# Prologue of the GpSimd gather/scatter pipeline, the handover from filling to the steady loop, in the GNN residual-layernorm kernel

A Trainium2 kernel in raw Bass, reviewed for correctness before it was run.

## The reference

~~~python
import numpy as np
import jax
import jax.numpy as jnp
def _softmax(x, axis=-1):
    return jax.nn.softmax(x, axis=axis)
def _gelu(x):
    return jax.nn.gelu(x, approximate=True)
def _silu(x):
    return jax.nn.silu(x)
def _sigmoid(x):
    return jax.nn.sigmoid(x)
def _layernorm(x, axis=-1, eps=1e-05):
    m = jnp.mean(x, axis=axis, keepdims=True)
    v = jnp.var(x, axis=axis, keepdims=True)
    return (x - m) / jnp.sqrt(v + eps)
def _scatter_add(tgt, idx, src, axis=0):
    return tgt.at[idx].add(src)
def _segment_sum(src, seg, n):
    return jax.ops.segment_sum(src, seg, n)
kernel_name = 'mk_gnn_resnorm_d1_gnn_r64_162c45'
def setup_inputs(seed: int=0):
    np.random.seed(seed)
    _w = jnp.asarray
    def _rec_inputs():
        import jax
        import jax.numpy as jnp
        _gk = jax.random.key(seed)
        x = -0.0003713 + 1 * jax.random.normal(jax.random.fold_in(_gk, 1), (100000, 128), jnp.float32)
        src = jax.random.randint(jax.random.fold_in(_gk, 2), (50000,), 0, 100000, jnp.int32)
        dst = jax.random.randint(jax.random.fold_in(_gk, 3), (50000,), 0, 100000, jnp.int32)
        _o = jnp.argsort(dst, stable=True)
        src = src[_o]
        dst = dst[_o]
        edge_weight = jax.random.uniform(jax.random.fold_in(_gk, 12), (50000,), jnp.float32, 0.0, 1)
        return (x, src, dst, edge_weight)
    x, src, dst, edge_weight = _rec_inputs()
    def _L0_gnn_setup():
        import jax, jax.numpy as jnp
        import numpy as np
        N = 100000
        E = 12500
        D = 128
        key = jax.random.key(seed)
        ks = jax.random.split(key, 12)
        s = lambda fan_in: 1.0 / np.sqrt(fan_in)
        return {'h': jax.random.normal(ks[0], (N, D), dtype=jnp.float32), 'w': jax.random.uniform(ks[1], (E,), dtype=jnp.float32), 'src': jax.random.randint(ks[2], (E,), 0, N, dtype=jnp.int32), 'dst': jax.random.randint(ks[3], (E,), 0, N, dtype=jnp.int32), 'W1': jax.random.uniform(ks[4], (2 * D + 1, D), jnp.float32, -s(2 * D + 1), s(2 * D + 1)), 'b1': jnp.zeros((D,), jnp.float32), 'W2': jax.random.uniform(ks[5], (D, D), jnp.float32, -s(D), s(D)), 'b2': jnp.zeros((D,), jnp.float32), 'U1': jax.random.uniform(ks[6], (2 * D, D), jnp.float32, -s(2 * D), s(2 * D)), 'c1': jnp.zeros((D,), jnp.float32), 'U2': jax.random.uniform(ks[7], (D, D), jnp.float32, -s(D), s(D)), 'c2': jnp.zeros((D,), jnp.float32)}
    _L0_gnn_all = _L0_gnn_setup()
    _L0_gnn_in = {k: v for k, v in _L0_gnn_all.items() if k in ('W1', 'b1', 'W2', 'b2', 'U1', 'c1', 'U2', 'c2')}
    del _L0_gnn_all
    return {'x': x, 'src': src, 'dst': dst, 'edge_weight': edge_weight, 'L0_gnn_W1': _L0_gnn_in['W1'], 'L0_gnn_b1': _L0_gnn_in['b1'], 'L0_gnn_W2': _L0_gnn_in['W2'], 'L0_gnn_b2': _L0_gnn_in['b2'], 'L0_gnn_U1': _L0_gnn_in['U1'], 'L0_gnn_c1': _L0_gnn_in['c1'], 'L0_gnn_U2': _L0_gnn_in['U2'], 'L0_gnn_c2': _L0_gnn_in['c2']}
def reference(x, src, dst, edge_weight, L0_gnn_W1, L0_gnn_b1, L0_gnn_W2, L0_gnn_b2, L0_gnn_U1, L0_gnn_c1, L0_gnn_U2, L0_gnn_c2):
    import jax
    import jax.numpy as jnp
    def _L0_gnn_ref(h, w, src, dst, W1, b1, W2, b2, U1, c1, U2, c2):
        import jax, jax.numpy as jnp
        import numpy as np
        N = 100000
        E = 12500
        D = 128
        n = h.shape[0]
        msg_in = jnp.concatenate([h[src], h[dst], w[:, None]], axis=1)
        msg = jax.nn.relu(msg_in @ W1 + b1) @ W2 + b2
        agg = jax.ops.segment_max(msg, dst, num_segments=n)
        deg = jax.ops.segment_sum(jnp.ones((dst.shape[0],), jnp.int32), dst, num_segments=n)
        agg = jnp.where((deg > 0)[:, None], agg, jnp.zeros((), h.dtype))
        upd_in = jnp.concatenate([h, agg], axis=1)
        return jax.nn.relu(upd_in @ U1 + c1) @ U2 + c2
    x = _layernorm(x + _L0_gnn_ref(x, edge_weight, src, dst, L0_gnn_W1, L0_gnn_b1, L0_gnn_W2, L0_gnn_b2, L0_gnn_U1, L0_gnn_c1, L0_gnn_U2, L0_gnn_c2), axis=-1)
    return x
_drawn_inputs = setup_inputs
def setup_inputs(seed=0):
    import zlib
    import numpy as np
    out = dict(_drawn_inputs(seed))
    spreads = {'L0_gnn_b1': (0.0, 2.0),
     'L0_gnn_b2': (0.0, 0.725),
     'L0_gnn_c1': (0.0, 0.1),
     'L0_gnn_c2': (0.0, 0.1)}
    factors = {'edge_weight': 48.452, 'L0_gnn_W1': 2.964}
    for name, (base, spread) in spreads.items():
        noise = np.random.default_rng([zlib.crc32(name.encode()), seed]).standard_normal(out[name].shape)
        drawn = base * np.exp(spread * noise) if base else spread * noise
        out[name] = jnp.asarray(drawn.astype(out[name].dtype))
    for name, factor in factors.items():
        out[name] = (out[name] * factor).astype(out[name].dtype)
    return out
~~~

## The kernel before

This version passed the check below.

~~~python
import numpy as np
import concourse.bass as bass
from concourse import mybir
from contextlib import ExitStack
P = 128
def build(nc, x, src, dst, edge_weight, W1, b1, W2, b2, U1, c1, U2, c2, out):
    f32, bf16, i32 = mybir.dt.float32, mybir.dt.bfloat16, mybir.dt.int32
    ALU, ACT = mybir.AluOpType, mybir.ActivationFunctionType
    ds = bass.ds
    N, D = x.shape
    E = src.shape[0]
    assert D == P
    EB = 512
    G = EB // P
    STEPS = -(-E // EB)
    NB = 2 * EB
    assert -(-N // NB) == STEPS
    RING = 4
    LONG = 8
    LAG = LONG - 1
    AHEAD = 1
    LEFT = STEPS % LONG
    ROUNDS = STEPS // LONG
    PE_ROUNDS = STEPS // RING
    assert LONG == 2 * RING and 1 <= LEFT < RING
    CH = -(-E // (P * P))
    EP = CH * P * P
    FULL = E // P
    REST = E - FULL * P
    CF = FULL // P
    RF = FULL - CF * P
    SKIP = 1 << 20
    NEG = -3.0e38
    EPS = 1e-5
    with ExitStack() as ctx:
        def sb(name, shape, dt=f32):
            return ctx.enter_context(nc.sbuf_tensor(name, shape, dt))
        def sem(name):
            return ctx.enter_context(nc.semaphore(name))
        mask_d = nc.dram_tensor("mask_d", (EP + 1,), bf16).ap()
        wpart_d = nc.dram_tensor("wpart_d", (CH * P, 3, 3, P), bf16).ap()
        part_d = nc.dram_tensor("part_d", (3, 2, D), bf16).ap()
        src_d, dst_d = (nc.dram_tensor(n, (E, 1), i32).ap() for n in ("src_d", "dst_d"))
        w_d = nc.dram_tensor("w_d", (E, 1), i32).ap()
        last_d = nc.dram_tensor("last_d", (STEPS, P, G * D), f32).ap()
        w1a, w1b, w2 = sb("w1a", [P, D]), sb("w1b", [P, D]), sb("w2", [P, D])
        u1a, u1b, u2 = sb("u1a", [P, D]), sb("u1b", [P, D]), sb("u2", [P, D])
        b1c, b2c, c1c, c1e, eps = (sb(n, [P, 1]) for n in ("b1c", "b2c", "c1c", "c1e", "eps"))
        eps2 = sb("eps2", [P, 1])
        mask0 = sb("mask0", [1, 1], bf16)
        ident = sb("ident", [P, P])
        row2 = sb("row2", [1, 2, D])
        part2 = sb("part2", [1, 3, 2, D], bf16)
        wc9 = sb("wc9", [P, D], bf16)
        c23 = sb("c23", [P, G * D], bf16)
        ones = sb("ones", [P, P], bf16)
        ints = sb("ints", [P, 3, CH, P], i32)
        wrow = sb("wrow", [P, CH, P])
        srcf, dstf, lastf, nowf, latef = (sb(n, [P, CH * P]) for n in ("srcf", "dstf", "lastf", "nowf", "latef"))
        limit = sb("limit", [P, CH * P], i32)
        flagp = sb("flagp", [P, 2])
        ones1 = sb("ones1", [P, 1])
        flags = sb("flags", [1, 2], i32)
        maskr = sb("maskr", [P, CH, P], bf16)
        wp = sb("wp", [P, CH, 3, P], bf16)
        src_t, dst_t, now_t, late_t = (sb(n, [P, CH * P], i32) for n in ("src_t", "dst_t", "now_t", "late_t"))
        CW = E // 16
        assert CW * 16 == E
        chunk = sb("chunk", [P, CW], i32)
        chunk_pos = sb("chunk_pos", [P, CW])
        before = sb("before", [P, CW])
        place = sb("place", [P, CH * P])
        place_i = sb("place_i", [P, CH * P], i32)
        count = sb("count", [P, CH * P])
        rank = sb("rank", [P, CH * P])
        moved = sb("moved", [P, 4], i32)
        gi = sb("gi", [P, RING, 2, G], i32)
        si = sb("si", [P, LONG, G], i32)
        li = sb("li", [P, RING, G], i32)
        xs = sb("xs", [P, RING, G, D])
        xd = sb("xd", [P, RING, G, D])
        mk = sb("mk", [P, RING, EB], bf16)
        w9 = sb("w9", [P, RING, EB], bf16)
        xn = sb("xn", [P, RING, 2 * G, D])
        on = sb("on", [P, RING, 2 * G, D])
        oe = sb("oe", [P, LONG, G, D])
        rs = sb("rs", [P, RING, G, D])
        xsT, xdT, h1, h2 = (sb(n, [P, EB]) for n in ("xsT", "xdT", "h1", "h2"))
        agg = sb("agg", [P, 2, EB])
        xnT = sb("xnT", [P, 2, EB])
        hn = sb("hn", [P, 2, EB])
        stats = sb("stats", [P, 3, G, 6])
        mv = sb("mv", [P, 3, G, 2])
        std = sb("std", [P, 3, G])
        rstd = sb("rstd", [P, 3, G])
        def bank(name):
            return ctx.enter_context(nc.psum_tensor(name, [P, EB], f32))
        pXs = bank("pXs")
        pXdH = bank("pXdH")
        pMU = bank("pMU")
        pZe = bank("pZe")
        pXn = bank("pXn")
        pHn = bank("pHn")
        pZn = [bank("pZn0"), bank("pZn1")]
        padded = sem("padded")
        consts_ok = sem("consts_ok")
        zeroed = sem("zeroed")
        ident_ok = sem("ident_ok")
        weights_in = sem("weights_in")
        rows_in = sem("rows_in")
        dst_in = sem("dst_in")
        edges_in = sem("edges_in")
        chain = sem("chain")
        sort_chain = sem("sort_chain")
        indices_ok = sem("indices_ok")
        scratch_ok = sem("scratch_ok")
        parts_ok = sem("parts_ok")
        parts_out = sem("parts_out")
        parts_in = sem("parts_in")
        scratch_out = sem("scratch_out")
        tables_T = sem("tables_T")
        b2u_done = sem("b2u_done")
        tables_ok = sem("tables_ok")
        c1e_ok = sem("c1e_ok")
        xn_in = [sem(f"xn_in{k}") for k in range(RING)]
        aux_in = [sem(f"aux_in{k}") for k in range(RING)]
        gathered = [sem(f"gathered{k}") for k in range(RING)]
        on_out = [sem(f"on_out{k}") for k in range(RING)]
        oe_out = [sem(f"oe_out{k}") for k in range(LONG)]
        gi_ok = sem("gi_ok")
        si_ok = sem("si_ok")
        li_ok = sem("li_ok")
        e_xT = sem("e_xT")
        e_h1 = sem("e_h1")
        e_msg = sem("e_msg")
        e_h2 = sem("e_h2")
        e_z = sem("e_z")
        n_xT = sem("n_xT")
        n_h = sem("n_h")
        n_z = sem("n_z")
        xsT_ok, xdT_ok = sem("xsT_ok"), sem("xdT_ok")
        h1_ok, h2_ok = sem("h1_ok"), sem("h2_ok")
        xnT_ok, hn_ok = sem("xnT_ok"), sem("hn_ok")
        agg_ok = sem("agg_ok")
        added = sem("added")
        stat_ok = sem("stat_ok")
        var_ok = sem("var_ok")
        std_ok = sem("std_ok")
        rstd_ok = sem("rstd_ok")
        norm_ok = sem("norm_ok")
        scattered = [sem(f"scattered{k}") for k in range(LONG)]
        rs_in = [sem(f"rs_in{k}") for k in range(RING)]
        late_out = [sem(f"late_out{k}") for k in range(RING)]
        iota_ok = sem("iota_ok")
        flag_in = sem("flag_in")
        flag_sum = sem("flag_sum")
        flag_ok = sem("flag_ok")
        chunk_free = sem("chunk_free")
        chunk_in = sem("chunk_in")
        compared = sem("compared")
        counted = sem("counted")
        moved_free = sem("moved_free")
        moved_ok = sem("moved_ok")
        moved_out = sem("moved_out")
        sorted_in = sem("sorted_in")
        NW = 10
        block = ctx.enter_context(nc.Block())
        @block.sync
        def _(sp):
            cr = "(c r l) -> r c l"
            def load_list(t, a, n, done):
                sp.dma_start(t[:, 0:CF, :], a[0:CF * P * P].rearrange(cr, r=P, l=P)).then_inc(done, 16)
                sp.dma_start(t[0:RF, CF, :], a[CF * P * P:FULL * P].rearrange("(r l) -> r l", l=P)).then_inc(done, 16)
                sp.dma_start(t[RF:RF + 1, CF, 0:n - FULL * P], a[FULL * P:n].rearrange("(r l) -> r l", r=1)
                             ).then_inc(done, 16)
            def load_edges(src, dst, weight, dst_done, done):
                load_list(ints[:, 1], dst, E, dst_done)
                load_list(ints[:, 2], dst[1:E], E - 1, dst_done)
                load_list(ints[:, 0], src, E, done)
                load_list(wrow[:, :, :].bitcast(i32), weight, E, done)
            sp.wait_ge(padded, 1)
            load_edges(src, dst, edge_weight.bitcast(i32), dst_in, edges_in)
            sp.dma_start(row2[0:1, 0, :], W1[2 * D:2 * D + 1, :]).then_inc(rows_in, 16)
            sp.dma_start(row2[0:1, 1, :], c2.rearrange("(a d) -> a d", a=1)).then_inc(rows_in, 16)
            for t, a in ((w1a, W1[0:D, :]), (w1b, W1[D:2 * D, :]), (u1a, U1[0:D, :]), (w2, W2[:, :]),
                         (u2, U2[:, :]), (u1b, U1[D:2 * D, :])):
                sp.dma_start(t[:, :], a).then_inc(weights_in, 16)
            for t, a in ((b1c, b1), (b2c, b2), (c1c, c1), (c1e, c1)):
                sp.dma_start(t[:, :], a.rearrange("(d a) -> d a", a=1)).then_inc(weights_in, 16)
            sp.wait_ge(flag_ok, 1)
            unsorted = sp.value_load(flags[0:1, 0:1])
            with sp.If(unsorted > 0):
                with sp.Fori(0, E // CW) as c:
                    sp.wait_ge(chunk_free, c + 1)
                    sp.dma_start(chunk[:, :], dst[ds(c * CW, CW)].rearrange("(a e) -> a e", a=1)
                                 .broadcast_to([P, CW])).then_inc(chunk_in, 16)
                sp.wait_ge(moved_out, 16 * 3 * CH * P)
                load_edges(*(t.rearrange("e a -> (e a)") for t in (src_d, dst_d, w_d)), sorted_in, sorted_in)
            def node_load(i, u):
                k, step, turn = u % RING, LONG * i + u, 2 * i + u // RING
                first = step * NB
                if isinstance(i, int):
                    first = min(first, N - NB)
                if not isinstance(i, int) or turn > 0:
                    sp.wait_ge(added, 3 * (step - RING) + 2)
                sp.dma_start(xn[:, k], x[ds(first, NB), :].rearrange("(p g) d -> p g d", p=P)
                             ).then_inc(xn_in[k], 16)
            def aux_load(i, u):
                k, step, turn = u % RING, LONG * i + u, 2 * i + u // RING
                if not isinstance(i, int) or turn > 0:
                    sp.wait_ge(agg_ok, step - RING + 1)
                sp.dma_start(mk[:, k], mask_d[ds(step * EB, EB)].rearrange("(a e) -> a e", a=1)
                             .broadcast_to([P, EB])).then_inc(aux_in[k], 16)
                sp.dma_start(w9[0:9, k].rearrange("q (t l) -> q t l", l=P),
                             wpart_d[ds(step * G, G)].rearrange("t c a l -> (c a) t l")).then_inc(aux_in[k], 16)
            def stores(i, u):
                k, step = u % RING, LONG * i + u
                sp.wait_ge(norm_ok, 3 * step + 2)
                p0 = (step * NB - (N - NB)) // (2 * G) if isinstance(i, int) and (step + 1) * NB > N else 0
                sp.dma_start(out[ds(step * NB, NB - p0 * 2 * G), :].rearrange("(p g) d -> p g d", g=2 * G),
                             on[p0:P, k]).then_inc(on_out[k], 16)
                with sp.If(late > 0):
                    sp.wait_ge(norm_ok, 3 * step + 3)
                    sp.dma_start(last_d[ds(step, 1)].rearrange("a p f -> (a p) f"),
                                 oe[:, u].rearrange("p g d -> p (g d)")).then_inc(oe_out[u], 16)
                with sp.Else():
                    sp.sem_inc(oe_out[u], 16)
            assert (STEPS * NB - N) % (2 * G) == 0
            node_load(0, 0)
            node_load(0, 1)
            sp.wait_ge(zeroed, 1)
            sp.wait_ge(parts_ok, 1)
            sp.dma_start(part_d.rearrange("(o c) k d -> o (c k d)", o=1),
                         part2[0:1].rearrange("p c k d -> p (c k d)")).then_inc(parts_out, 16)
            sp.wait_ge(parts_out, 16)
            for c in range(3):
                sp.dma_start(wc9[3 * c:3 * c + 3, :],
                             part_d[c, 0:1, :].broadcast_to([3, D])).then_inc(parts_in, 16)
            sp.dma_start(c23[0:3, :].rearrange("c (g d) -> c g d", g=G),
                         part_d[:, 1:2, :].broadcast_to([3, G, D])).then_inc(parts_in, 16)
            sp.wait_ge(scratch_out, 16 * 5)
            aux_load(0, 0)
            aux_load(0, 1)
            sp.wait_ge(flag_ok, 2)
            late = sp.value_load(flags[0:1, 1:2])
            def step_of(i, u):
                j, v = i + (u + 2) // LONG, (u + 2) % LONG
                if not isinstance(i, int) or LONG * j + v < STEPS:
                    node_load(j, v)
                    aux_load(j, v)
                stores(i, u)
            for u in range(LONG):
                step_of(0, u)
            with sp.Fori(1, ROUNDS - 1) as i:
                for u in range(LONG):
                    step_of(i, u)
            for u in range(LONG):
                step_of(ROUNDS - 1, u)
            for u in range(LEFT):
                step_of(ROUNDS, u)
            for j in range(LONG):
                sp.wait_ge(oe_out[j], 16 * (ROUNDS + (j < LEFT)))
                sp.wait_ge(scattered[j], 16 * G * (ROUNDS + (j < LEFT)))
            def row_load(i, u):
                if not isinstance(i, int) or i > 0:
                    sp.wait_ge(late_out[u], 16 * G * i)
                sp.dma_start(rs[:, u].rearrange("p g d -> p (g d)"),
                             last_d[ds(RING * i + u, 1)].rearrange("a p f -> (a p) f")).then_inc(rs_in[u], 16)
            with sp.If(late > 0):
                for u in range(RING):
                    row_load(0, u)
                with sp.Fori(1, STEPS // RING) as i:
                    for u in range(RING):
                        row_load(i, u)
                for u in range(STEPS % RING):
                    row_load(STEPS // RING, u)
                for j in range(RING):
                    sp.wait_ge(late_out[j], 16 * G * (STEPS // RING + (j < STEPS % RING)))
        @block.gpsimd
        def _(pool):
            pool.memset(ident[:, :], 0.0).then_inc(ident_ok, 1)
            pool.memset(wc9[:, :], 0.0)
            pool.memset(c23[:, :], 0.0)
            pool.memset(w9[:, :, :], 0.0).then_inc(zeroed, 1)
            pool.wait_ge(ident_ok, 1)
            pool.affine_select(out=ident[:, :], in_=ident[:, :], compare_op=ALU.not_equal, fill=1.0, base=0,
                               pattern=[[-1, P]], channel_multiplier=1).then_inc(ident_ok, 1)
            for c in range(CH):
                last = pool.iota(limit[:, c * P:(c + 1) * P], pattern=[[0, P]],
                          base=(c * P + 1) * (NB // G) + AHEAD * NB, channel_multiplier=NB // G)
            last.then_inc(iota_ok, 1)
            pool.wait_ge(flag_ok, 1)
            unsorted = pool.value_load(flags[0:1, 0:1])
            with pool.If(unsorted > 0):
                for c in range(CH):
                    pool.iota(place_i[:, c * P:(c + 1) * P], pattern=[[1, P]], base=c * P * P,
                              channel_multiplier=P)
                pool.iota(chunk[:, :], pattern=[[1, CW]], base=0, channel_multiplier=0).then_inc(iota_ok, 1)
                pool.sem_inc(moved_free, 1)
                with pool.Fori(0, CH * P) as c:
                    pool.wait_ge(moved_ok, c + 1)
                    pool.nop(nofuse=True)
                    for k, t in ((1, src_d), (2, dst_d), (3, w_d)):
                        pool.indirect_dma_start(t[:, :], bass.IndirectOffsetOnAxis(ap=moved[:, 0:1], axis=0),
                                                moved[:, k:k + 1], None, bounds_check=E - 1, oob_is_err=False
                                                ).then_inc(moved_out, 16)
                    pool.wait_ge(moved_out, (c + 1) * 48)
                    pool.nop(nofuse=True)
                    pool.sem_inc(moved_free, 1)
            def gathers(i, u):
                k, step, turn = u % RING, LONG * i + u, 2 * i + u // RING
                reused = not isinstance(i, int) or turn > 0
                pool.wait_ge(gi_ok, step + 1)
                if reused:
                    pool.wait_ge(e_xT, step - RING + 1)
                pool.nop(nofuse=True)
                for j in range(G):
                    pool.indirect_dma_start(xs[:, k, j, :], None, x[:, :],
                                            bass.IndirectOffsetOnAxis(ap=gi[:, k, 0, j:j + 1], axis=0)
                                            ).then_inc(gathered[k], 16)
                if reused:
                    pool.wait_ge(added, 3 * (step - RING) + 3)
                    pool.nop(nofuse=True)
                for j in range(G):
                    pool.indirect_dma_start(xd[:, k, j, :], None, x[:, :],
                                            bass.IndirectOffsetOnAxis(ap=gi[:, k, 1, j:j + 1], axis=0)
                                            ).then_inc(gathered[k], 16)
            def scatters(i, u):
                step = LONG * i + u
                pool.wait_ge(si_ok, step + 1)
                pool.wait_ge(norm_ok, 3 * step + 3)
                if not isinstance(i, int) or step + AHEAD < STEPS:
                    pool.wait_ge(on_out[(u + AHEAD) % RING], 16 * (2 * i + (u + AHEAD) // RING + 1))
                pool.nop(nofuse=True)
                for j in range(G):
                    pool.indirect_dma_start(out[:, :], bass.IndirectOffsetOnAxis(ap=si[:, u, j:j + 1], axis=0),
                                            oe[:, u, j, :], None, bounds_check=N - 1, oob_is_err=False
                                            ).then_inc(scattered[u], 16)
            for u in range(LAG):
                gathers(0, u)
            for j in range(AHEAD):
                pool.wait_ge(on_out[j], 16)
            gathers(0, LAG)
            scatters(0, 0)
            with pool.Fori(1, ROUNDS) as i:
                for u in range(LONG):
                    gathers(i, u)
                    scatters(i - (u < LAG), (u - LAG) % LONG)
            for u in range(LEFT):
                gathers(ROUNDS, u)
                scatters(ROUNDS - 1, (u - LAG) % LONG)
            for step in range(STEPS - LAG, STEPS):
                scatters(step // LONG, step % LONG)
            for j in range(LONG):
                pool.wait_ge(scattered[j], 16 * G * (ROUNDS + (j < LEFT)))
            def late_scatters(i, u):
                pool.wait_ge(li_ok, RING * i + u + 1)
                pool.wait_ge(rs_in[u], 16 * (i + 1))
                pool.nop(nofuse=True)
                for j in range(G):
                    pool.indirect_dma_start(out[:, :], bass.IndirectOffsetOnAxis(ap=li[:, u, j:j + 1], axis=0),
                                            rs[:, u, j, :], None, bounds_check=N - 1, oob_is_err=False
                                            ).then_inc(late_out[u], 16)
            pool.wait_ge(flag_ok, 2)
            late = pool.value_load(flags[0:1, 1:2])
            with pool.If(late > 0):
                with pool.Fori(0, STEPS // RING) as i:
                    for u in range(RING):
                        late_scatters(i, u)
                for u in range(STEPS % RING):
                    late_scatters(STEPS // RING, u)
                for j in range(RING):
                    pool.wait_ge(late_out[j], 16 * G * (STEPS // RING + (j < STEPS % RING)))
        @block.tensor
        def _(pe):
            def flag_count(k):
                pe.wait_ge(flag_in, k + 1)
                nc.tensor.matmul(pHn[0:1, k:k + 1], flagp[:, k:k + 1], ones1[:, :], start=True, stop=True
                                 ).then_inc(flag_sum, 1)
            def turn_tables(k, pair):
                pe.wait_ge(indices_ok, k + 1)
                for bk, t in pair:
                    for c in range(CH):
                        nc.tensor.transpose(bk[:, c * P:(c + 1) * P], t[:, c * P:(c + 1) * P], ident[:, :]
                                            ).then_inc(tables_T, 1)
            pe.wait_ge(consts_ok, 1)
            flag_count(0)
            pe.wait_ge(ident_ok, 2)
            turn_tables(0, ((pXs, srcf), (pXdH, dstf)))
            flag_count(1)
            turn_tables(1, ((pMU, nowf), (pXn, latef)))
            pe.wait_ge(weights_in, 16 * NW)
            nc.tensor.matmul(pZe[:, 0:1], u1b[:, :], b2c[:, :], start=True, stop=True).then_inc(b2u_done, 1)
            pe.wait_ge(tables_ok, 4)
            pe.wait_ge(flag_ok, 2)
            def transpose_edges(i, u):
                pe.wait_ge(gathered[u], 16 * 2 * G * (i + 1))
                for bk, t in ((pXs, xs), (pXdH, xd)):
                    for j in range(G):
                        last = nc.tensor.transpose(bk[:, j * P:(j + 1) * P], t[:, u, j, :], ident[:, :])
                last.then_inc(e_xT, 1)
            def transpose_nodes(i, u, b):
                if b == 0:
                    pe.wait_ge(xn_in[u], 16 * (i + 1))
                else:
                    pe.wait_ge(xnT_ok, 2 * (RING * i + u) + 1)
                for j in range(G):
                    last = nc.tensor.transpose(pXn[:, j * P:(j + 1) * P], xn[:, u, b * G + j, :], ident[:, :])
                last.then_inc(n_xT, 1)
            def message_hidden(i, u):
                step = RING * i + u
                pe.wait_ge(aux_in[u], 32 * (i + 1))
                pe.wait_ge(xsT_ok, step + 1)
                pe.wait_ge(xdT_ok, step + 1)
                nc.tensor.matmul(pXdH[:, :], wc9[:, :], w9[:, u, :], start=True, stop=False)
                nc.tensor.matmul(pXdH[:, :], w1a[:, :], xsT[:, :], start=False, stop=False)
                nc.tensor.matmul(pXdH[:, :], w1b[:, :], xdT[:, :], start=False, stop=True).then_inc(e_h1, 1)
            def messages(i, u):
                pe.wait_ge(h1_ok, RING * i + u + 1)
                nc.tensor.matmul(pMU[:, :], w2[:, :], h1[:, :], start=True, stop=True).then_inc(e_msg, 1)
            def update_hidden(i, u):
                pe.wait_ge(agg_ok, RING * i + u + 1)
                nc.tensor.matmul(pMU[:, :], u1a[:, :], xdT[:, :], start=True, stop=False)
                nc.tensor.matmul(pMU[:, :], u1b[:, :], agg[:, u % 2, :], start=False, stop=True).then_inc(e_h2, 1)
            def updates(bk, hT, done):
                nc.tensor.matmul(bk[:, :], ones[:, :], c23[:, :], start=True, stop=False)
                for j in range(G):
                    last = nc.tensor.matmul(bk[:, j * P:(j + 1) * P], hT[:, j * P:(j + 1) * P], u2[:, :],
                                            start=False, stop=(j == G - 1))
                last.then_inc(done, 1)
            def node_hidden(i, u, b):
                pe.wait_ge(xnT_ok, 2 * (RING * i + u) + b + 1)
                nc.tensor.matmul(pHn[:, :], u1a[:, :], xnT[:, b, :], start=True, stop=True).then_inc(n_h, 1)
            def node_updates(i, u, b, first):
                step = RING * i + u
                pe.wait_ge(hn_ok, 2 * step + b + 1)
                if not first:
                    pe.wait_ge(added, 3 * (step - 1) + b + 1)
                updates(pZn[b], hn[:, b, :], n_z)
            def edge_updates(i, u, first):
                step = RING * i + u
                pe.wait_ge(h2_ok, step + 1)
                if not first:
                    pe.wait_ge(added, 3 * (step - 1) + 3)
                updates(pZe, h2[:, :], e_z)
            def step_of(i, u, first=False, last=False):
                j, v = i + (u + 1) // RING, (u + 1) % RING
                message_hidden(i, u)
                transpose_nodes(i, u, 1)
                node_hidden(i, u, 0)
                messages(i, u)
                node_updates(i, u, 0, first)
                node_hidden(i, u, 1)
                update_hidden(i, u)
                node_updates(i, u, 1, first)
                if not last:
                    transpose_edges(j, v)
                    transpose_nodes(j, v, 0)
                edge_updates(i, u, first)
            pe.wait_ge(c1e_ok, 1)
            pe.wait_ge(parts_in, 16 * 4)
            transpose_edges(0, 0)
            transpose_nodes(0, 0, 0)
            for u in range(RING):
                step_of(0, u, first=(u == 0))
            with pe.Fori(1, PE_ROUNDS) as i:
                for u in range(RING):
                    step_of(i, u)
            for u in range(LEFT):
                step_of(PE_ROUNDS, u, last=(u == LEFT - 1))
        @block.scalar
        def _(act):
            def gather_rows(i, u):
                k, turn = u % RING, 2 * i + u // RING
                if not isinstance(i, int) or turn > 0:
                    act.wait_ge(gathered[k], 16 * 2 * G * turn)
                col = (LONG * i + u) * G
                nc.scalar.copy(gi[:, k, 0, :], src_t[:, ds(col, G)])
                nc.scalar.copy(gi[:, k, 1, :], dst_t[:, ds(col, G)]).then_inc(gi_ok, 1)
            def scatter_rows(i, u):
                if not isinstance(i, int) or i > 0:
                    act.wait_ge(scattered[u], 16 * G * i)
                nc.scalar.copy(si[:, u, :], now_t[:, ds((LONG * i + u) * G, G)]).then_inc(si_ok, 1)
            act.wait_ge(consts_ok, 1)
            nc.scalar.activation(eps2[:, :], eps[:, :], ACT.Sqrt)
            act.wait_ge(tables_ok, 2)
            for u in range(RING):
                gather_rows(0, u)
            act.wait_ge(scratch_ok, 1)
            for c in range(3):
                act.dma_start(wpart_d[:, c].rearrange("(c r) a l -> r c (a l)", r=P),
                              wp[:, :, :, :].rearrange("r c a l -> r c (a l)")).then_inc(scratch_out, 16)
            act.dma_start(mask_d[1:1 + EP].rearrange("(c r l) -> r c l", r=P, l=P), maskr[:, :, :]
                          ).then_inc(scratch_out, 16)
            act.dma_start(mask_d[0:1].rearrange("(a b) -> a b", a=1), mask0[0:1, :]).then_inc(scratch_out, 16)
            act.wait_ge(c1e_ok, 1)
            act.wait_ge(weights_in, 16 * NW)
            act.wait_ge(tables_ok, 4)
            def edge_rows_T(i, u):
                step = LONG * i + u
                act.wait_ge(e_xT, step + 1)
                nc.scalar.copy(xsT[:, :], pXs[:, :]).then_inc(xsT_ok, 1)
                nc.scalar.copy(xdT[:, :], pXdH[:, :]).then_inc(xdT_ok, 1)
            def node_rows_T(i, u, b):
                act.wait_ge(n_xT, 2 * (LONG * i + u) + b + 1)
                nc.scalar.copy(xnT[:, b, :], pXn[:, :]).then_inc(xnT_ok, 1)
            def node_relu(i, u, b):
                act.wait_ge(n_h, 2 * (LONG * i + u) + b + 1)
                nc.scalar.activation(hn[:, b, :], pHn[:, :], ACT.Relu, bias=c1c[:, :]).then_inc(hn_ok, 1)
            def root(i, u, b):
                act.wait_ge(var_ok, 3 * (LONG * i + u) + b + 1)
                nc.scalar.activation(std[:, b, :], mv[:, b, :, 1], ACT.Sqrt, bias=eps[:, :]).then_inc(std_ok, 1)
            def step_of(i, u, last=False):
                step = LONG * i + u
                j, v = i + (u + 1) // LONG, (u + 1) % LONG
                step_before = (i - 1, LONG - 1) if u == 0 else (i, u - 1)
                if isinstance(i, int) and step == 0:
                    step_before = None
                act.wait_ge(e_h1, step + 1)
                nc.scalar.activation(h1[:, :], pXdH[:, :], ACT.Relu, bias=b1c[:, :]).then_inc(h1_ok, 1)
                if step_before:
                    root(*step_before, 2)
                node_rows_T(i, u, 1)
                node_relu(i, u, 0)
                node_relu(i, u, 1)
                root(i, u, 0)
                act.wait_ge(e_h2, step + 1)
                nc.scalar.activation(h2[:, :], pMU[:, :], ACT.Relu, bias=c1e[:, :]).then_inc(h2_ok, 1)
                if not last:
                    edge_rows_T(j, v)
                    node_rows_T(j, v, 0)
                scatter_rows(i, u)
                if not isinstance(i, int) or LONG * i + u + RING < STEPS:
                    gather_rows(i + (u + RING) // LONG, (u + RING) % LONG)
                root(i, u, 1)
            edge_rows_T(0, 0)
            node_rows_T(0, 0, 0)
            for u in range(LONG):
                step_of(0, u)
            with act.Fori(1, ROUNDS - 1) as i:
                for u in range(LONG):
                    step_of(i, u)
            for u in range(LONG):
                step_of(ROUNDS - 1, u)
            for u in range(LEFT):
                step_of(ROUNDS, u, last=(u == LEFT - 1))
            root(ROUNDS, LEFT - 1, 2)
            def late_rows(i, u):
                if not isinstance(i, int) or i > 0:
                    act.wait_ge(late_out[u], 16 * G * i)
                nc.scalar.copy(li[:, u, :], late_t[:, ds((RING * i + u) * G, G)]).then_inc(li_ok, 1)
            act.wait_ge(flag_ok, 2)
            late = act.value_load(flags[0:1, 1:2])
            with act.If(late > 0):
                for u in range(RING):
                    late_rows(0, u)
                with act.Fori(1, STEPS // RING) as i:
                    for u in range(RING):
                        late_rows(i, u)
                for u in range(STEPS % RING):
                    late_rows(STEPS // RING, u)
        @block.vector
        def _(dve):
            links = [0]
            def link(ins):
                links[0] += 1
                ins.then_inc(chain, 1)
                dve.wait_ge(chain, links[0])
            sort_links = [0]
            def sort_link(ins):
                sort_links[0] += 1
                ins.then_inc(sort_chain, 1)
                dve.wait_ge(sort_chain, sort_links[0])
            nc.vector.memset(ints[:, 0, CF, :], 0)
            nc.vector.memset(ints[:, 1, CF, :], SKIP)
            nc.vector.memset(ints[:, 2, CF, :], SKIP)
            nc.vector.memset(wrow[:, CF, :], 0.0).then_inc(padded, 1)
            nc.vector.memset(eps[:, :], EPS)
            nc.vector.memset(ones1[:, :], 1.0)
            nc.vector.memset(mask0[:, :], NEG)
            nc.vector.memset(ones[:, :], 1.0).then_inc(consts_ok, 1)
            def three_parts(parts, rest):
                for a, part in enumerate(parts):
                    link(nc.vector.tensor_copy(part, rest))
                    if a < 2:
                        link(nc.vector.tensor_tensor(rest, rest, part, ALU.subtract))
            dve.wait_ge(dst_in, 16 * 6)
            dve.wait_ge(consts_ok, 1)
            flat = [ints[:, k].rearrange("r c l -> r (c l)") for k in range(3)]
            wflat = wrow[:, :, :].rearrange("r c l -> r (c l)")
            def flag(k, which):
                link(nc.vector.tensor_reduce(flagp[:, k:k + 1], which, mybir.AxisListType.X, ALU.max))
                dve.nop(nofuse=True)
                dve.sem_inc(flag_in, 1)
            def flag_integer(k):
                dve.wait_ge(flag_sum, k + 1)
                nc.vector.tensor_copy(flags[0:1, k:k + 1], pHn[0:1, k:k + 1]).then_inc(flag_ok, 1)
            link(nc.vector.tensor_tensor(lastf[:, :], flat[2], flat[1], ALU.is_lt))
            flag(0, lastf[:, :])
            flag_integer(0)
            dve.wait_ge(flag_ok, 1)
            dve.wait_ge(edges_in, 16 * 6)
            unsorted = dve.value_load(flags[0:1, 0:1])
            with dve.If(unsorted > 0):
                UNIT = 2.0 ** -16
                dve.wait_ge(iota_ok, 2)
                sort_link(nc.vector.memset(rank[:, :], 0.0))
                sort_link(nc.vector.tensor_copy(dstf[:, :], flat[1]))
                nc.vector.tensor_scalar(place[:, :], place_i[:, :], UNIT, None, ALU.mult)
                sort_link(nc.vector.tensor_scalar(chunk_pos[:, :], chunk[:, :], UNIT, None, ALU.mult))
                dve.nop(nofuse=True)
                dve.sem_inc(chunk_free, 1)
                with dve.Fori(0, E // CW) as c:
                    dve.wait_ge(chunk_in, 16 * (c + 1))
                    dve.nop(nofuse=True)
                    dve.sem_inc(counted, 1)
                    with dve.Fori(0, CH * P) as m:
                        dve.wait_ge(counted, c * (CH * P + 2) + m + 1)
                        nc.vector.scalar_tensor_tensor(out=before[:, :], in0=chunk[:, :],
                                                       scalar=dstf[:, ds(m, 1)], in1=chunk_pos[:, :],
                                                       op0=ALU.subtract, op1=ALU.add).then_inc(compared, 1)
                        dve.wait_ge(compared, c * (CH * P) + m + 1)
                        nc.vector.tensor_scalar(before[:, :], before[:, :], place[:, ds(m, 1)], None, ALU.is_lt,
                                                ALU.add, accum_out=count[:, ds(m, 1)]).then_inc(counted, 1)
                    dve.wait_ge(counted, (c + 1) * (CH * P + 2) - 1)
                    nc.vector.tensor_tensor(rank[:, :], rank[:, :], count[:, :], ALU.add)
                    nc.vector.tensor_scalar(place[:, :], place[:, :], -CW * UNIT, None, ALU.add).then_inc(counted, 1)
                    dve.wait_ge(counted, (c + 1) * (CH * P + 2))
                    dve.nop(nofuse=True)
                    dve.sem_inc(chunk_free, 1)
                sort_link(nc.vector.tensor_scalar(lastf[:, :], flat[1], float(SKIP), None, ALU.is_lt))
                sort_link(nc.vector.scalar_tensor_tensor(out=rank[:, :], in0=rank[:, :], scalar=float(-SKIP),
                                                         in1=lastf[:, :], op0=ALU.add, op1=ALU.mult))
                sort_link(nc.vector.tensor_scalar(rank[:, :], rank[:, :], float(SKIP), None, ALU.add))
                with dve.Fori(0, CH * P) as m:
                    dve.wait_ge(moved_free, m + 1)
                    nc.vector.tensor_copy(moved[:, 0:1], rank[:, ds(m, 1)])
                    nc.vector.tensor_copy(moved[:, 1:2], flat[0][:, ds(m, 1)])
                    nc.vector.tensor_copy(moved[:, 2:3], flat[1][:, ds(m, 1)])
                    nc.vector.tensor_copy(moved[:, 3:4].bitcast(f32), wflat[:, ds(m, 1)]).then_inc(moved_ok, 1)
                dve.wait_ge(sorted_in, 16 * 12)
                dve.nop(nofuse=True)
            nc.vector.tensor_copy(srcf[:, :], flat[0])
            nc.vector.tensor_scalar(dstf[:, :], flat[1], float(N - 1), None, ALU.min).then_inc(indices_ok, 1)
            link(nc.vector.tensor_tensor(lastf[:, :], flat[1], flat[2], ALU.not_equal))
            def tables(k, pair):
                for n, (t, bk) in enumerate(pair):
                    dve.wait_ge(tables_T, CH * (2 * k + n + 1))
                    nc.vector.tensor_copy(t[:, :], bk[:, 0:CH * P]).then_inc(tables_ok, 1)
            tables(0, ((src_t, pXs), (dst_t, pXdH)))
            dve.wait_ge(rows_in, 32)
            three_parts([part2[:, a] for a in range(3)], row2[:, :, :])
            dve.nop(nofuse=True)
            dve.sem_inc(parts_ok, 1)
            nc.vector.tensor_scalar(maskr[:, :, :].rearrange("r c l -> r (c l)"), lastf[:, :], NEG, None, ALU.mult)
            three_parts([wp[:, :, a, :] for a in range(3)], wrow[:, :, :])
            dve.nop(nofuse=True)
            dve.sem_inc(scratch_ok, 1)
            dve.wait_ge(iota_ok, 1)
            link(nc.vector.tensor_tensor(latef[:, :], flat[1], limit[:, :], ALU.is_ge))
            link(nc.vector.tensor_tensor(latef[:, :], latef[:, :], lastf[:, :], ALU.mult))
            nc.vector.tensor_tensor(nowf[:, :], lastf[:, :], latef[:, :], ALU.subtract)
            flag(1, latef[:, :])
            for t in (nowf, latef):
                link(nc.vector.scalar_tensor_tensor(out=t[:, :], in0=flat[1], scalar=float(-SKIP), in1=t[:, :],
                                                    op0=ALU.add, op1=ALU.mult))
                link(nc.vector.tensor_scalar(t[:, :], t[:, :], float(SKIP), None, ALU.add))
            dve.nop(nofuse=True)
            dve.sem_inc(indices_ok, 1)
            flag_integer(1)
            tables(1, ((now_t, pMU), (late_t, pXn)))
            dve.wait_ge(b2u_done, 1)
            dve.wait_ge(weights_in, 16 * NW)
            nc.vector.tensor_tensor(c1e[:, :], c1e[:, :], pZe[:, 0:1], ALU.add).then_inc(c1e_ok, 1)
            def running_max(i, u, first=False):
                step = LONG * i + u
                dve.wait_ge(e_msg, step + 1)
                if not first:
                    dve.wait_ge(agg_ok, step)
                nc.vector.tensor_tensor_scan(agg[:, u % 2, :], mk[:, u % RING, :], pMU[:, :],
                                             NEG if first else agg[:, (u + 1) % 2, EB - 1:EB],
                                             ALU.add, ALU.max).then_inc(agg_ok, 1)
            def result(u, b):
                k = u % RING
                if b < 2:
                    return on[:, k, b * G:(b + 1) * G, :], pZn[b], xn[:, k, b * G:(b + 1) * G, :]
                return oe[:, u], pZe, xd[:, k]
            def residual(i, u, b):
                z, bk, rows = result(u, b)
                batch = 3 * (LONG * i + u) + b
                if b < 2:
                    dve.wait_ge(n_z, 2 * (LONG * i + u) + b + 1)
                else:
                    dve.wait_ge(e_z, LONG * i + u + 1)
                turn = 2 * i + u // RING
                if b == 0 and (not isinstance(i, int) or turn > 0):
                    dve.wait_ge(on_out[u % RING], 16 * turn)
                if b == 2 and (not isinstance(i, int) or i > 0):
                    dve.wait_ge(oe_out[u], 16 * i)
                    dve.wait_ge(scattered[u], 16 * G * i)
                nc.vector.tensor_tensor(z, bk[:, :].rearrange("p (g d) -> p g d", g=G), rows, ALU.add
                                        ).then_inc(added, 1)
                dve.wait_ge(added, batch + 1)
                for g in range(G):
                    last = nc.vector.bn_stats(stats[:, b, g, :], z[:, g, :])
                last.then_inc(stat_ok, 1)
                dve.wait_ge(stat_ok, batch + 1)
                dve.nop(nofuse=True)
                for g in range(G):
                    last = nc.vector.bn_aggr(mv[:, b, g, :], stats[:, b, g, :])
                last.then_inc(var_ok, 1)
            def normalise(i, u, b):
                z, _, _ = result(u, b)
                batch = 3 * (LONG * i + u) + b
                dve.wait_ge(std_ok, batch + 1)
                nc.vector.reciprocal(rstd[:, b, :], std[:, b, :]).then_inc(rstd_ok, 1)
                dve.wait_ge(rstd_ok, batch + 1)
                for g in range(G):
                    last = nc.vector.tensor_scalar(z[:, g, :], z[:, g, :], mv[:, b, g, 0:1], rstd[:, b, g:g + 1],
                                                   ALU.subtract, ALU.mult)
                last.then_inc(norm_ok, 1)
            def step_of(i, u, first=False):
                running_max(i, u, first)
                residual(i, u, 0)
                residual(i, u, 1)
                normalise(i, u, 0)
                residual(i, u, 2)
                normalise(i, u, 1)
                normalise(i, u, 2)
            for u in range(LONG):
                step_of(0, u, first=(u == 0))
            with dve.Fori(1, ROUNDS) as i:
                for u in range(LONG):
                    step_of(i, u)
            for u in range(LEFT):
                step_of(ROUNDS, u)
_INS = ['x', 'src', 'dst', 'edge_weight', 'L0_gnn_W1', 'L0_gnn_b1', 'L0_gnn_W2', 'L0_gnn_b2',
        'L0_gnn_U1', 'L0_gnn_c1', 'L0_gnn_U2', 'L0_gnn_c2']
def kernel(**inputs):
    import concourse.bacc as _bacc
    from concourse.bass_utils import run_bass_kernel_spmd as _run
    nc = _bacc.Bacc("TRN2", target_bir_lowering=False, num_devices=1)
    arrays, args = {}, []
    for name in _INS:
        a = np.ascontiguousarray(inputs[name])
        arrays[f"in_{name}_dram"] = a
        args.append(nc.dram_tensor(f"in_{name}_dram", a.shape, mybir.dt.from_np(a.dtype), kind="ExternalInput").ap())
    x = inputs['x']
    args.append(nc.dram_tensor("out_0_dram", x.shape, mybir.dt.float32, kind="ExternalOutput").ap())
    build(nc, *args)
    r = _run(nc, [arrays], core_ids=[0])
    return r.results[0]["out_0_dram"]
~~~

## The change

The GpSimd queue runs row gathers `LAG` steps ahead of the row scatters. The prologue first issues the gathers that have no scatter beside them, and then the part of round 0 where each gather is paired with a scatter. That paired part is now a loop from `LAG` to `LONG`, in the same gather-then-scatter form as the steady `Fori` body, so the prologue follows from the lag and the ring length.

~~~diff
--- before.py
+++ after.py
@@ -339,10 +339,11 @@
             for u in range(LAG):
                 gathers(0, u)
             for j in range(AHEAD):
                 pool.wait_ge(on_out[j], 16)
-            gathers(0, LAG)
-            scatters(0, 0)
+            for u in range(LAG, LONG):
+                gathers(0, u)
+                scatters(0, u - LAG)
             with pool.Fori(1, ROUNDS) as i:
                 for u in range(LONG):
                     gathers(i, u)
                     scatters(i - (u < LAG), (u - LAG) % LONG)
~~~

## The check

The check is the build for the chip, then a run in the instruction-level simulator with its race detector on. The run must end, and the outputs must be finite and agree with the reference within bounds. The ways it can end:

A. it passes
B. a data race: two accesses to the same memory (SBUF, PSUM or DRAM) that nothing orders, a PSUM bank conflict among them
C. a semaphore race: a wait that different increments can meet, or an increment or clear that is not ordered with a wait and can change what the wait sees
D. deadlock or hang: instructions wait on each other for ever, whether the build finds the cycle, the simulator stops, or the run times out
E. NaN or inf turns up in an output or on the way
F. wrong values: finite, but they differ from the reference by more than the check allows
G. a read of memory that was never written or still holds another tile's data, or an access out of bounds
H. the build refuses the kernel: no space, an operand or instruction that the hardware rules do not allow, or a check of the builder such as low-precision accumulation
I. the chip stops the program with an error

## The review, before the run

**What the new loop emits.** `LONG = 8` and `LAG = LONG - 1` = 7, so `range(LAG, LONG)` is the single value 7. The body is `gathers(0, 7)` followed by `scatters(0, 0)`. The removed lines were `gathers(0, LAG)` and `scatters(0, 0)`, with the same integer arguments. All of this is Python at build time, so the instruction stream on every engine should be unchanged.

**Python scope.** `u` is already a loop variable in this function, from `for u in range(LAG)`. `gathers`, `scatters` and `late_scatters` take `u` as a parameter, so none captures the outer one. The later loops rebind it before use. `i` is the literal 0, so the `isinstance(i, int)` branches resolve as before.

**Step counts.** E = 50000 and EB = 512 give STEPS = 98. N = 100000 and NB = 1024 also give 98. ROUNDS = 12, LEFT = 2 and PE_ROUNDS = 24. The asserts hold.

**Coverage of scatters.**
- The prologue does step 0.
- The `Fori` at i = 1, u = 0 calls `scatters(i - 1, (0 - 7) % 8)`, which is step 1. Its u = 7 calls step 8.
- The loop ends at i = 11, u = 7 with step 88.
- The `LEFT` loop does 89 and 90, and `range(STEPS - LAG, STEPS)` does 91 to 97.
- Every step appears once. The final waits `16 * G * (ROUNDS + (j < LEFT))` ask for 13 scatters on slots 0 and 1 and 12 on the others, which matches.

**Coverage of gathers.** The prologue does 0 to 7, the `Fori` 8 to 95 and the tail 96 and 97. Each step adds 2·G·16 = 128 to `gathered[k]`, and PE waits for `16 * 2 * G * (i + 1)`.

**`gathers(0, 7)`, the place where deadlock is most plausible.** Here k = 3 and turn = 1.
- It waits for `gi_ok` ≥ 8, which ACT reaches through `gather_rows(0, 7)` in its step 3. That call needs `gathered[3]` ≥ 128, from step 3's gathers, already issued.
- It waits for `e_xT` ≥ 4, so the old `xs` slot has been transposed.
- It waits for `added` ≥ 3·3 + 3 = 12, so step 3's edge residual has read the old `xd` slot.
- None of these needs scatter 0. In round 0, `residual` skips its `scattered` wait and `scatter_rows` skips its own. First use of `scattered[0]` ≥ 64 is at step 8, after `scatters(0, 0)` has been issued.

**`scatters(0, 0)`.** It waits for `si_ok` ≥ 1, `norm_ok` ≥ 3 and `on_out[1]` ≥ 16. The preceding `for j in range(AHEAD): pool.wait_ge(on_out[j], 16)` covers store 0.
- Step s admits only rows below `limit`. For its last edge row that is 1024(s + 1) + 1024 = 1024(s + 2), the end of store s + 1. So for step 0 both stores that can overlap `out` have landed.
- The next scatter waits for `on_out[2]`, and earlier stores stay covered by program order of the waits.

**Reuse of `oe` and `si`.** DVE waits for `scattered[u]` ≥ `16 * G * i` and `oe_out[u]` before rewriting `oe`. ACT waits for `scattered[u]` before rewriting `si`. Neither line is touched.

**Semaphores.** No wait value or increment differs, so no wait gains a second way of being met. The DMA increments stay multiples of 16, with the full count awaited, as the Trainium skill's "DMA: Bandwidth & Descriptors" requires.

**Memory, numerics and build rules.** PSUM banks, dtypes, tiles and matmul start flags are the same as in the version that passed. The unsorted and late paths are also untouched.

**Least trust** goes to the pairing `scatters(0, u - LAG)`. With a smaller `LAG`, several scatters would run in the prologue and the steady index `i - (u < LAG)` would have to agree with it. At `LAG` = 7 there is one trip, and it agrees.

Chances: A 97%, B 0.6%, C 0.4%, D 0.8%, E 0.1%, F 0.5%, G 0.2%, H 0.3%, I 0.1%.

Forecast: A

## The result

The version passed the check.

## An earlier try

An earlier version of this change deadlocked:

~~~text
DeadlockException: Deadlock detected!
simulate(): machine quiescent with 46 timeline(s) still parked — deadlock:
  core 0 I-1142: parked on SemWait { wait: SyncWait { sync_type: semaphore, id: 144, ant_name: Some("gi_ok"), wait_mode: sem_ge_reg, wait_value: None, wait_reg: Some("Pool_tmp_1138") }, receive_overhead_ns: 8 }
  core 0 I-202: parked on SemWait { wait: SyncWait { sync_type: semaphore, id: 167, ant_name: Some("norm_ok"), wait_mode: sem_ge_imm, wait_value: Some(17), wait_reg: None }, receive_overhead_ns: 0 }
  core 0 I-2233: parked on DeviceAcquire { device: Engine { engine: PE, component: WAIT_STAGE }, role: OTHER, parts: DeviceParts { mask: 65535, mode: 0 } }
  core 0 I-2233: parked on SemWait { wait: SyncWait { sync_type: semaphore, id: 130, ant_name: Some("gathered2"), wait_mode: sem_ge_reg, wait_value: None, wait_reg: Some("PE_tmp_2157") }, receive_overhead_ns: 29 }
  core 0 I-2234: parked on DeviceAcquire { device: Engine { engine: PE, component: WAIT_STAGE }, role: OTHER, parts: DeviceParts { mask: 65535, mode: 0 } }
  core 0 I-2235: parked on DeviceAcquire { device: Engine { engine: PE, component: WAIT_STAGE }, role: OTHER, parts: DeviceParts { mask: 65535, mode: 0 } }
[cut]
~~~

From that version to this one:

~~~diff
--- before.py
+++ after.py
@@ -17,7 +17,7 @@
     assert -(-N // NB) == STEPS
     RING = 4
     LONG = 8
-    LAG = LONG - 3
+    LAG = LONG - 1
     AHEAD = 1
     LEFT = STEPS % LONG
     ROUNDS = STEPS // LONG
@@ -340,8 +340,9 @@
                 gathers(0, u)
             for j in range(AHEAD):
                 pool.wait_ge(on_out[j], 16)
-            gathers(0, LAG)
-            scatters(0, 0)
+            for u in range(LAG, LONG):
+                gathers(0, u)
+                scatters(0, u - LAG)
             with pool.Fori(1, ROUNDS) as i:
                 for u in range(LONG):
                     gathers(i, u)
~~~

## Why

**At this `LAG` nothing changes in the program.** `LONG = 8` and `LAG = LONG - 1` give 7, so `for u in range(LAG, LONG):` has one trip, u = 7. It issues `gathers(0, 7)` and `scatters(0, 0)`, with the same integer arguments as the two removed lines. The printed version before the change passed with those lines.

**Handover to the steady loop.** The prologue must gather steps 0 to 7 and scatter steps 0 to 7 − LAG.
- The first steady trip calls `gathers(1, 0)`, which is step 8.
- It then calls `scatters(i - (u < LAG), (u - LAG) % LONG)`. At LAG = 7 that is step 1.
- The tail ends at step 97, so each of the 98 steps is gathered and scattered once.

**What orders the paired calls.**
- `gathers(0, 7)` waits for `gi_ok` ≥ 8, `e_xT` ≥ 4 and `added` ≥ 12. All of these come from steps up to 3 and from row gathers already issued.
- `scatters(0, 0)` waits for `norm_ok` ≥ 3 and for `on_out[1]`. `pool.wait_ge(on_out[j], 16)` has already covered store 0.
- Rows below `limit` for step 0 end at 2048, so they lie within those two stores.

**The slip that broke it: the earlier try.** There `LAG` was 5 and the prologue still held one pair. It gathered steps 0 to 5 and scattered step 0. The steady loop then began with gather 8 and scatter 3. Gathers 6 and 7 and scatters 1 and 2 were never issued. The counts fit the printed parks:

- PE, in `step_of(1, 1)` (step 5), calls `transpose_edges(1, 2)` before `edge_updates`. It waits for `gathered[2]` ≥ 16·8·2 = 256. Only gather 2 has used that slot, so it stands at 128. This fits the park on `gathered2` with a register value.
- ACT, in step 5, reaches `edge_rows_T(0, 6)` before `gather_rows(1, 1)`. It needs `e_xT` ≥ 7, which PE has not raised. So `gi_ok` stops at 9: four from ACT's prologue and one from each of steps 0 to 4.
- Pool, in the first `Fori` trip, passes `gathers(1, 0)` with `gi_ok` ≥ 9. It also passes `scatters(0, 3)`, since store 4 is out. It then waits in `gathers(1, 1)` for `gi_ok` ≥ 10. This fits the park on `gi_ok`. The next gather into slot 2, step 10, stands behind it in Pool's order.
- DVE needs `e_z` ≥ 6 for step 5's `residual(…, 2)`, which comes before `normalise(…, 1)`. So `norm_ok` stops at 16, and SP waits in `stores(0, 5)` for 3·5 + 2 = 17. That value is printed.

Pool waits for ACT, ACT for PE, and PE for a gather that Pool's code left out.

**What separates the two versions.** Two things changed between them: `LAG` went from 5 to 7, and the pair became a loop. The version before the change has `LAG` 7 with the single pair and passed, so 7 alone is enough. The loop at `LAG` 5 was not run. By the code it would issue gathers 5 to 7 and scatters 0 to 2, which meets the steady loop's gather 8 and scatter 3.

**Not settled.** The register values and the ACT and DVE parks are not in the printed part of the trace. The positions above come from counting the code.

## On a chip

The pass covers the branches that the drawn inputs took. The gather, scatter and store slots are reused behind a wait, direct or through another engine's semaphore, for the full count on the slot's DMA semaphore, and the Trainium skill's "DMA: Bandwidth & Descriptors" page gives that as the condition for the data having landed. No chip run is shown.

## The review in hindsight

The forecast was right. The deciding step was "`range(LAG, LONG)` is the single value 7", together with the observation that the emitted calls match the removed ones. The coverage counts and the wait values of `gathers(0, 7)` then confirmed the handover from the prologue to the steady loop.

The last paragraph pointed at the right spot but did not work the agreement out for a smaller lag. It said that with a smaller `LAG` "the steady index `i - (u < LAG)` would have to agree with it". The steady index already begins at scatter `LONG - LAG` and gather `LONG` for any lag from 1 to 7. In the earlier try it was the prologue that did not follow the lag: with one fixed pair it is correct only when `LONG - LAG` is 1. Putting 5 into the removed lines would have shown gathers 6 and 7 and scatters 1 and 2 missing, which is how the earlier try hung.

## What to carry to other kernels

When the lag of a software pipeline changes, list the step numbers issued by the prologue, by the first steady trip and by the tail, and check that every step occurs exactly once. A hand-unrolled prologue can hide a fixed lag: here one gather/scatter pair fits only `LAG = LONG - 1`, and at `LONG - 3` the skipped gathers starved a semaphore and the machine deadlocked. When a later version passes, ask which of its changes was needed; here the old pair already passed at the larger lag.
